# A change to a kernel

A Trainium2 kernel in raw Bass. Each change is traced through the code before it is run; then its result is given, and at the end why.

## The inputs

From the reference program:

~~~python
kernel_name = 'mk_gnn_ffn_d1_gnn_r32_7d39a7'
_drawn_inputs = setup_inputs
def setup_inputs(seed: int=0):
    np.random.seed(seed)
    _w = jnp.asarray
    def _rec_inputs():
        import jax
        import jax.numpy as jnp
        _gk = jax.random.key(seed)
        x = -0.0002117 + 1 * jax.random.normal(jax.random.fold_in(_gk, 1), (3125, 256), jnp.float32)
        src = jax.random.randint(jax.random.fold_in(_gk, 2), (50000,), 0, 3125, jnp.int32)
        dst = jax.random.randint(jax.random.fold_in(_gk, 3), (50000,), 0, 3125, jnp.int32)
        _o = jnp.argsort(dst, stable=True)
        src = src[_o]
        dst = dst[_o]
        return (x, src, dst)
    x, src, dst = _rec_inputs()
    def _L0_gnn_setup():
        import jax, jax.numpy as jnp
        import numpy as np
        N_NODES = 3125
        N_EDGES = 100000
        D = 256
        key = jax.random.key(seed)
        ks = jax.random.split(key, 6)
        x = jax.random.normal(ks[0], (N_NODES, D), dtype=jnp.float32)
        edge_src = jax.random.randint(ks[1], (N_EDGES,), 0, N_NODES, dtype=jnp.int32)
        edge_dst = jax.random.randint(ks[2], (N_EDGES,), 0, N_NODES, dtype=jnp.int32)
        w = jnp.ones((1,), dtype=jnp.float32) * 3.0
        W1 = jax.random.normal(ks[3], (64, D), dtype=jnp.float32) * 0.05
        W2 = jax.random.normal(ks[4], (32, 64), dtype=jnp.float32) * 0.1
        W3 = jax.random.normal(ks[5], (D, 32), dtype=jnp.float32) * 0.1
        return {'x': x, 'edge_src': edge_src, 'edge_dst': edge_dst, 'w': w, 'W1': W1, 'W2': W2, 'W3': W3}
    _L0_gnn_all = _L0_gnn_setup()
    _L0_gnn_in = {k: v for k, v in _L0_gnn_all.items() if k in ('w', 'W1', 'W2', 'W3')}
    del _L0_gnn_all
    def _L0_ffn_setup():
        import jax, jax.numpy as jnp
        import numpy as np
        TOP_K = 2
        key = jax.random.key(seed)
        ks = jax.random.split(key, 4)
        B, L, D, H, E = (8, 128, 256, 1024, 8)
        s = 0.02
        return {'x': jax.random.normal(ks[0], (B, L, D), jnp.float32), 'Wg': jax.random.normal(ks[1], (D, E), jnp.float32) * s, 'bg': jnp.zeros((E,), jnp.float32), 'W1': jax.random.normal(ks[2], (E, D, H), jnp.float32) * s, 'b1': jnp.zeros((E, H), jnp.float32), 'W2': jax.random.normal(ks[3], (E, H, D), jnp.float32) * s, 'b2': jnp.zeros((E, D), jnp.float32)}
    _L0_ffn_all = _L0_ffn_setup()
    _L0_ffn_in = {k: v for k, v in _L0_ffn_all.items() if k in ('Wg', 'bg', 'W1', 'b1', 'W2', 'b2')}
    del _L0_ffn_all
    return {'x': x, 'src': src, 'dst': dst, 'L0_gnn_w': _L0_gnn_in['w'], 'L0_gnn_W1': _L0_gnn_in['W1'], 'L0_gnn_W2': _L0_gnn_in['W2'], 'L0_gnn_W3': _L0_gnn_in['W3'], 'L0_ffn_Wg': _L0_ffn_in['Wg'], 'L0_ffn_bg': _L0_ffn_in['bg'], 'L0_ffn_W1': _L0_ffn_in['W1'], 'L0_ffn_b1': _L0_ffn_in['b1'], 'L0_ffn_W2': _L0_ffn_in['W2'], 'L0_ffn_b2': _L0_ffn_in['b2']}
def setup_inputs(seed=0):
    import zlib
    import numpy as np
    out = dict(_drawn_inputs(seed))
    spreads = {'L0_ffn_bg': (0.0, 0.328), 'L0_ffn_b1': (0.0, 0.633), 'L0_ffn_b2': (0.0, 0.1)}
    factors = {}
    for name, (base, spread) in spreads.items():
        noise = np.random.default_rng([zlib.crc32(name.encode()), seed]).standard_normal(out[name].shape)
        drawn = base * np.exp(spread * noise) if base else spread * noise
        out[name] = jnp.asarray(drawn.astype(out[name].dtype))
    for name, factor in factors.items():
        out[name] = (out[name] * factor).astype(out[name].dtype)
    return out
~~~

## The kernel

This version passes the check below. Parts that the changes do not touch are left out, as marked.

~~~python
import math
from contextlib import ExitStack
import concourse.bass as bass
from concourse import mybir
P = 128
NODES, D, EDGES = 3125, 256, 50000
F1, F2 = 64, 32
EXPERTS, HID, TOPK = 8, 1024, 2
TILES = -(-NODES // P)
ROWS = TILES * P
TAIL = NODES - (TILES - 1) * P
# ... lines 12 to 24 stand in the diff
GAP_RING = 4
# ... lines 26 to 32 stand in the diff
CHUNK = 1024
CHUNKS = 2 * EXPERTS * D * HID // (P * CHUNK)
HALF = CHUNK // 2
# ... lines 36 to 38 left out
Z_SCALE, X_SCALE, W_SCALE, H_SCALE = 2.0**5, 2.0**11, 2.0**8, 2.0**4
PADDED_POSITION = 65536.0
def gnn_moe(nc, x, src, dst, w, w1gT, w2gT, w3gT, wg, bg, weights, b1, b2, out):
    fp32, fp16, i32 = mybir.dt.float32, mybir.dt.float16, mybir.dt.int32
    ALU, ACT, AX = mybir.AluOpType, mybir.ActivationFunctionType, mybir.AxisListType
    z_table = nc.dram_tensor("z_table", (ROWS, P), fp16).ap()
    x_table = nc.dram_tensor("x_table", (ROWS + P, 2 * D), fp16).ap()
    ctx = ExitStack()
    with ctx:
        def sb(name, shape, dt=fp32):
            return ctx.enter_context(nc.sbuf_tensor(name, shape, dt))
        def sem(name):
            return ctx.enter_context(nc.semaphore(name))
        w_hi = sb("w_hi", [P, CHUNKS * 1024], fp16)
        w_lo = sb("w_lo", [P, CHUNKS * 1024], fp16)
        shared = sb("shared", [P, EXPERTS * HID])
        z_ring = shared[:, 0:Z_SLOTS * P // 2].bitcast(fp16)
        hot = shared[:, Z_SLOTS * P // 2:(Z_SLOTS + HOT_RING) * P // 2].bitcast(fp16).rearrange(
# ... lines 57 to 77 stand in the diff
            return spare[:, a:a + n]
        def sort_tiles(cols):
            blocks, pairs = TILES, cols + TILES - 1
            at = dict(
                is_block=sort_part(blocks * cols // 2).bitcast(fp16),
                running=sort_part(blocks * cols // 2 + 1).bitcast(fp16),
                low=sort_part(PERM_RING * P // 2).bitcast(fp16).rearrange("p (r n) -> p r n", r=PERM_RING),
                high=sort_part(PERM_RING * (cols + pairs) // 2).bitcast(fp16).rearrange("p (r n) -> p r n", r=PERM_RING),
                gap=sort_part(GAP_RING * pairs // 2).bitcast(fp16).rearrange("p (r n) -> p r n", r=GAP_RING),
                past=sort_part(pairs // 2).bitcast(fp16))
            for name in ("block_i", "place_i", "tile_i"):
                at[name] = sort_part(cols).bitcast(i32)
            for name in ("block", "base", "in_block", "to", "low_f", "tile_f", "less_pair"):
                at[name] = sort_part(cols)
# ... lines 92 to 101 stand in the diff
        xn2T = [a.rearrange("p (j d) -> p j d", j=GROUP)
                for a in (shared[:, TILES * D:(TILES + GROUP) * D],
# ... lines 104 to 111 stand in the diff
        w3_parts = sb("w3_parts", [3 * F2, D], fp16)
        wgate = sb("wgate", [P, 2, EXPERTS])
        bg_rep = sb("bg_rep", [P, EXPERTS])
        w_rep = sb("w_rep", [P, 1])
        ident = sb("ident", [P, P])
        ident16 = sb("ident16", [P, P], fp16)
        w_ident = sb("w_ident", [P, P])
        fold = sb("fold", [P, F1])
        zero16 = sb("zero16", [P, P], fp16)
# ... lines 121 to 131 left out
        rstd = sb("rstd", [P, TILES])
        nmr = sb("nmr", [P, TILES])
# ... lines 134 to 158 left out
        SLOT_COLS = 5
# ... lines 160 to 172 left out
        before = rows_flat[:, P:2 * P]
# ... lines 174 to 183 left out
        h_hi, h_lo, hT_hi, hT_lo = halves[0:2], halves[2:4], halves[4:6], halves[6:8]
        x_rows = [xs_flat[:, 4 * HID:4 * HID + D].bitcast(fp16), z_flat[:, HID + D:HID + 2 * D].bitcast(fp16)]
        assert 4 * HID + D <= TILES * D - EXPERTS * D
# ... lines 187 to 192 stand in the diff
        ps_ends = ps[0:TILES, 7 * BANK + 260:7 * BANK + 261]
        ps_path = ps[0:1, 7 * BANK + 264:7 * BANK + 264 + P]
        ps_idle = ps[:, 6 * BANK:7 * BANK]
        ps_u = ps[0:F1, 0:GROUP * P]
# ... lines 197 to 199 left out
        ps_count = ps[:, 0:2 * TE]
        ps_slot = ps[:, BANK:BANK + 2 * SLOT_TILES]
        ps_hid = ps[:, 0:HID]
# ... lines 203 to 212 stand in the diff
            "h_lo_ok y_ps y_a_ok y_ok y_scattered "
        ).split()}
        held = {e.engine: sem(f"held{n}") for n, e in enumerate((nc.gpsimd, nc.vector))}
        z_in = [sem(f"z_in{j}") for j in range(Z_SEMS)]
# ... lines 217 to 220 left out
        x_in = [sem(f"x_in{g}") for g in range(GROUPS)]
        x1_stored = [sem(f"x1_stored{g}") for g in range(GROUPS)]
        table_z = z_table.rearrange("(i p) c -> p i c", p=P)
        table_x = x_table.rearrange("(i p) c -> p i c", p=P)
# ... lines 225 to 233 stand in the diff
            return ap.rearrange("p (o k) -> p o k", o=1).broadcast_to([P, n, ap.shape[1]])
        def bcast_in(ap, n):
            return ap.rearrange("p (k o) -> p k o", o=1).broadcast_to([P, ap.shape[1], n])
        def peeled(eng, n):
            yield 0
            with eng.Fori(1, n) as i:
                yield i
        def freed(eng, name, n):
            if not (isinstance(n, int) and n <= 0):
                eng.wait_ge(S[name], n)
        def hold(eng):
            eng.sem_inc(held[eng.engine], 1)
# ... lines 246 to 251 stand in the diff
            for g in range(GROUPS):
                tiles = slice(g * GROUP, min((g + 1) * GROUP, full))
                sp.dma_start(xs[:, tiles, :], x[tiles.start * P:tiles.stop * P, :].rearrange(
# ... lines 255 to 261 stand in the diff
            sp.dma_start(wgate[:, :, :], wg.rearrange("(c p) e -> p c e", p=P)).then_inc(S["params_in"], 16)
            sp.dma_start(bg_rep[:, :], bg.rearrange("(o e) -> o e", o=1).broadcast_to([P, EXPERTS])).then_inc(S["params_in"], 16)
            sp.dma_start(w_rep[:, :], w.rearrange("(o e) -> o e", o=1).broadcast_to([P, 1])).then_inc(S["params_in"], 16)
            with sp.Fori(0, GROUPS) as g:
                sp.wait_ge(S["z_lo"], g + 1)
                sp.dma_start(table_z[:, bass.ds(g * GROUP, GROUP), :],
                             z_tab[:, bass.ds(g * GROUP, GROUP), :]).then_inc(S["z_stored"], 16)
            for s in range(2):
                sp.dma_start(stage[:, s, :], wflat[0, :, s * HALF:(s + 1) * HALF]).then_inc(w_in[s], 16)
# ... lines 271 to 281 left out
            for g in range(GROUPS):
                group = slice(g * GROUP, (g + 1) * GROUP)
# ... lines 284 to 303 left out
        def _(pool):
# ... lines 305 to 323 left out
            pool.wait_ge(S["const_chain"], 15)
            select(fold[:, :], ALU.not_equal, 1.0, -F1, [[-1, F1]], 1)
            imprecise = dict(allow_small_or_imprecise_dtypes=True)
            for ap, pattern, base, mult in (
# ... lines 328 to 333 stand in the diff
                (row_iota[:, :], [[0, TOPK], [P, TILES]], 1, 1),
# ... lines 335 to 358 stand in the diff
            pool.iota(lo_iota, pattern=[[1, P]], base=0, channel_multiplier=0, **imprecise).then_inc(S["const2"], 1)
            pool.wait_ge(S["const2"], 2)
            pool.affine_select(out=before, in_=before, compare_op=ALU.is_gt, fill=0.0, base=0,
                               pattern=[[1, P]], channel_multiplier=-1).then_inc(S["const2"], 1)
            pool.sem_inc(S["values_ok"], 4)
            with pool.Fori(0, TOPK * TILES // (2 * SLOT_COLS)) as i:
                for s in range(2):
                    cols = bass.ds(i * (2 * SLOT_COLS) + s * SLOT_COLS, SLOT_COLS)
# ... lines 367 to 374 left out
            def gather(t):
                if t > 1:
                    pool.wait_ge(S["tok_ps"], t - 1)
                pool.indirect_dma_start(
                    out=x_rows[t % 2], out_offset=None, in_=x_table,
                    in_offset=bass.IndirectOffsetOnAxis(ap=slot_row[:, t:t + 1], axis=0)).then_inc(tok_in[t % 2], 16)
            def scatter(t):
# ... lines 382 to 384 left out
                pool.indirect_dma_start(
                    out=out, out_offset=bass.IndirectOffsetOnAxis(ap=slot_row[:, t:t + 1], axis=0),
                    in_=y_b, in_offset=None, compute_op=ALU.add).then_inc(S["y_scattered"], 16)
# ... lines 388 to 393 left out
        @block.vector
        def _(dve):
            dve.memset(xs[:, full:TILES, :], 0.0).then_inc(S["zeros"], 1)
# ... lines 397 to 402 stand in the diff
                    dve.bn_stats(bn[:, i, :], xs[:, i, :]).then_inc(S[n_stats], 1)
                dve.wait_ge(S[n_stats], (g + 1) * GROUP)
                for i in range(g * GROUP, (g + 1) * GROUP):
                    dve.bn_aggr(mv[:, i, :], bn[:, i, :]).then_inc(S[n_aggr], 1)
            def scales(batches, b, n_std, n_rstd, n_nmr):
                part = batches[b]
                dve.wait_ge(S[n_std], b + 1)
                dve.reciprocal(rstd[:, part], std[:, part]).then_inc(S[n_rstd], 1)
                dve.wait_ge(S[n_rstd], b + 1)
# ... lines 412 to 423 stand in the diff
            def z_halves(g):
# ... lines 425 to 432 stand in the diff
                                  ALU.subtract).then_inc(S["z_lo"], 1)
            chained = [0]
            def sort_step(ins):
# ... lines 436 to 438 left out
            def rank(c):
                at, cols, pairs = sorts[c], COLS[c], PAIRS[c]
# ... lines 441 to 474 left out
                dve.scalar_tensor_tensor(at["less_pair"], at["tile_f"], -1.0, at["block"],
                                         ALU.mult, ALU.subtract).then_inc(S["ranked"], 1)
                dve.wait_ge(S["lanes_ok"], 2 * c + 1)
                dve.wait_ge(S["paths_ps"], c + 1)
                if c > 1:
                    dve.wait_ge(S["pair_done"], FIRST_PAIR[c - 1])
                path = ps_path[:, 0:pairs]
                dve.tensor_scalar(paths[:, 0, c % 2, 0:pairs], path, float(P), None, ALU.mult).then_inc(S["paths_ok"], 1)
                dve.scalar_tensor_tensor(paths[:, 1, c % 2, 0:pairs], path, float(-P), iota128[0:1, 0:pairs],
# ... lines 484 to 490 stand in the diff
                dve.tensor_scalar(at["low"][:, slot], iota0[:, :], at["low_f"][:, one], None, ALU.is_equal)
                dve.tensor_scalar(high[:, 0:cols], iota1[:, 0:cols], at["tile_f"][:, one], at["to"][:, one],
# ... lines 493 to 499 stand in the diff
                                ps_perm[:, cols:cols + PAIRS[c]]).then_inc(S["lanes_ok"], 1)
            def one_hot(c, i):
                n = FIRST_PAIR[c] + i
                if n >= HOT_RING:
# ... lines 504 to 548 stand in the diff
                dve.wait_ge(S["lanes_ok"], 2 * c + 2)
                for i in range(PAIRS[c]):
                    if c + 1 < SORTS:
                        for j in share(i, PAIRS[c], COLS[c + 1], AHEAD):
                            permute(c + 1, j)
# ... lines 554 to 562 stand in the diff
            def low_h2(g):
                low = slice(F2, 2 * F2)
                dve.wait_ge(S["h2_hi"], g + 1)
                dve.scalar_tensor_tensor(hid2T[low, :], ps_h2[low, :], 0.0, hid2T[low, :],
                                         ALU.max, ALU.subtract).then_inc(S["h2_ok"], 1)
            def x1_rows(g):
                rows = xs[:, g * GROUP:(g + 1) * GROUP, :].rearrange("p j d -> p (j d)")
                dve.wait_ge(S["h3_sb_ok"], g + 1)
                dve.tensor_tensor(rows, h3_sb[g % 2], rows, ALU.add).then_inc(S["x1_ok"], 1)
                dve.wait_ge(S["x1_ok"], g + 1)
                stats(g, ("stats2", "aggr2"))
            def x_low(g):
                group = slice(g * GROUP, (g + 1) * GROUP)
# ... lines 576 to 706 left out
            tile(TURNS - 1, 0)
            tile(TURNS - 1, 1, last=True)
            add_b2(SLOT_TILES - 2)
# ... lines 710 to 715 stand in the diff
            def load_table(function):
                act.activation(unread[:, :], eps_t[:, :], function).then_inc(S["table_loaded"], 1)
            def deviations(part, n_aggr, n_std):
# ... lines 719 to 725 stand in the diff
                for j in range(GROUP):
                    act.wait_ge(S[n_ps], GROUP * g + (j + 1))
# ... lines 728 to 745 stand in the diff
                if j >= PERM_RING:
                    act.wait_ge(S["perm_done"], n + 1 - PERM_RING)
# ... lines 748 to 753 stand in the diff
            def rows(i):
                row = xs[:, i, :]
                act.activation(row, row, ACT.Identity, bias=nmr[:, i:i + 1], scale=rstd1[:, i:i + 1]).then_inc(S["xs_ok"], 1)
            gap(0, 0)
# ... lines 758 to 764 stand in the diff
                for i in range(PAIRS[c]):
# ... lines 766 to 777 stand in the diff
            act.wait_ge(S["w_lo_ok"], 2 * CHUNKS)
            def h3_rows(g):
                act.wait_ge(S["h3_ps"], g + 1)
                freed(act, "x1_ok", g - 1)
                act.activation(h3_sb[g % 2], ps_h3, ACT.Relu, scale=1.0 / (H_SCALE * W_SCALE)).then_inc(S["h3_sb_ok"], 1)
            for g in range(GROUPS):
                act.wait_ge(S["u_ps"], g + 1)
                freed(act, "h2_ps", g)
                act.activation(hid1T[0:F1, :], ps_u, ACT.Relu, scale=H_SCALE / Z_SCALE).then_inc(S["h1_ok"], 1)
# ... lines 787 to 793 left out
            for g in range(GROUPS):
                group = slice(g * GROUP, (g + 1) * GROUP)
# ... lines 796 to 829 left out
            weigh(SLOT_TILES - 1)
        @block.tensor
        def _(pe):
# ... lines 833 to 841 stand in the diff
                    pe.wait_ge(S[n_rows], GROUP * g + (j + 1))
                    freed(pe, n_sb, GROUP * g + (j + 1 - GROUP))
                    for c in range(2):
                        last = pe.transpose(ps_t[j][:, c * P:(c + 1) * P], rows[:, j, c * P:(c + 1) * P], ident[:, :])
                    last.then_inc(S[n_ps], 1)
            def z_product(g):
                freed(pe, "z_lo", g - 1)
                for j in range(GROUP):
                    pe.wait_ge(S["xnT_sb"], GROUP * g + (j + 1))
                    for c in range(2):
                        last = pe.matmul(ps_z[g % 2][:, j * F1:(j + 1) * F1], xnT[g % 2][:, j, c * P:(c + 1) * P],
                                         w1g[:, c, :], start=c == 0, stop=c == 1)
                last.then_inc(S["z_ps"], 1)
            def ranks(c):
                cols = COLS[c]
# ... lines 857 to 863 left out
            def path(c):
                pe.wait_ge(S["past_ok"], c + 1)
                pe.matmul(ps_path[:, 0:PAIRS[c]], ones16[0:TILES, 0:1], sorts[c]["past"][0:TILES, 0:PAIRS[c]],
# ... lines 867 to 874 stand in the diff
                          start=j == 0, stop=j == cols - 1).then_inc(S["perm_done"], 1)
            def pair_values(c, i, which, most):
                at = paths[:, which, c % 2, i:i + PAIR_LOADS]
# ... lines 878 to 880 left out
            def pair(c, i, block, tile):
                n = FIRST_PAIR[c] + i
                if i < COLS[c]:
                    t = FIRST_TILE[c] + i
                    pe.wait_ge(z_in[t % Z_SEMS], 16 * (t // Z_SEMS) + 16)
# ... lines 886 to 906 stand in the diff
                    path(c + 1)
                pe.wait_ge(S["paths_ok"], 2 * c + 2)
                for i in range(PAIRS[c]):
# ... lines 910 to 929 stand in the diff
                freed(pe, "h2_ok", g)
                pe.matmul(ps_h2[:, 0:BANK], w2g[:, :], hid1T[0:F1, 0:BANK], start=True, stop=True)
                pe.matmul(ps_h2[:, BANK:], w2g[:, :], hid1T[0:F1, BANK:], start=True, stop=True).then_inc(S["h2_ps"], 1)
            def widen(g):
                pe.wait_ge(S["h2_ok"], g + 1)
                freed(pe, "h3_sb_ok", g)
                for j in range(GROUP):
                    last = pe.matmul(ps_h3[:, j * D:(j + 1) * D], hid2T[0:3 * F2, j * P:(j + 1) * P], w3_parts[:, :],
# ... lines 938 to 948 left out
            def gates(g):
                for j in range(GROUP):
                    at = (g * GROUP + j) * EXPERTS
                    pe.wait_ge(S["xn2T_sb"], GROUP * g + (j + 1))
                    for c in range(2):
                        last = pe.matmul(ps_gate[:, at:at + EXPERTS], xn2T[g % 2][:, j, c * P:(c + 1) * P], wgate[:, c, :],
# ... lines 955 to 1066 left out
~~~

## The check

Each version is built for the chip and then run in the instruction-level simulator with its race detector on. The run must end, and the outputs must be finite and agree with the reference within bounds. A version can fail by a data race, a semaphore race, a deadlock, NaN or inf, wrong values, a read of memory that it has not written, or a refusal by the build. The simulator fills memory that was never written with NaN and refuses most reads of bytes that still belong to an earlier tile.

## Change 1, to the kernel above

~~~diff
--- before.py
+++ after.py
@@ -12,13 +12,18 @@
 GROUP = 5
 GROUPS = TILES // GROUP
 EDGE_TILES = 392
-COLS = (24, 48, 80, 80, 80, 80)
-FIRST_TILE = (0, 24, 72, 152, 232, 312)
-PAIRS = (48, 72, 104, 104, 104, 104)
-FIRST_PAIR = (0, 48, 120, 224, 328, 432, 536)
-HALVES = (3, 6, 12, 12, 12, 19)
+DENSE = 32
+DENSE_COLS = 1600
+DENSE_HOTS = 3
+COLS = (48, 64, 80, 84, 84)
+FIRST_TILE = (32, 80, 144, 224, 308)
+FIRST_SORTED = tuple(n - DENSE for n in FIRST_TILE)
+PAIRS = (72, 88, 104, 108, 108)
+FIRST_PAIR = (0, 72, 160, 264, 372, 480)
+HALVES = (0, 6, 14, 20, 24)
+LATE_HALVES = 10
 SORTS = len(COLS)
-Z_SLOTS = 80
+Z_SLOTS = 84
 Z_SEMS = 16
 HOT_RING = 16
 PERM_RING = 8
@@ -26,7 +31,8 @@
 PAIR_LOADS = 4
 AHEAD = 0.45
 HALVES_AHEAD = 0.8
-ROWS_WINDOW = 3
+DENSE_AHEAD = 0.7
+ROWS_WINDOW = 4
 BANK = 512
 SLOT_TILES = (TOPK * NODES + EXPERTS * (P - 1)) // P
 TURNS = SLOT_TILES // 2
@@ -57,21 +63,34 @@
             "p (r n) -> p r n", r=HOT_RING)
         iota0, iota128 = (shared[:, (Z_SLOTS + HOT_RING + n) * P // 2:(Z_SLOTS + HOT_RING + n + 1) * P // 2].bitcast(fp16)
                           for n in range(2))
-        paths = shared[0:1, (Z_SLOTS + HOT_RING + 2) * P // 2:].bitcast(i32).rearrange("o (w h i) -> o w h i", w=2, h=2)
+        taken = (Z_SLOTS + HOT_RING + 2) * P // 2
+        paths = shared[0:1, taken:taken + 4 * PAIRS[-1]].bitcast(i32).rearrange("o (w h i) -> o w h i", w=2, h=2)
+        taken += 4 * PAIRS[-1]
+        dense_rows = [shared[:, a:a + P // 2].bitcast(fp16)
+                      for a in range(taken, EXPERTS * HID - P // 2 + 1, P // 2)][:DENSE]
+        late = CHUNKS * 1024 - LATE_HALVES * HALF
+        dense_rows += [w_hi[:, a:a + P] for a in range(late, late + (DENSE - len(dense_rows)) * P, P)]
+        late += (DENSE - (EXPERTS * HID - taken) // (P // 2)) * P
+        dense_iota = w_hi[:, late:late + DENSE_COLS]
+        assert late + 2 * DENSE_COLS + 4 * DENSE <= CHUNKS * 1024
         agg_sb = shared[:, 0:ROWS]
         b1_rep = shared[:, :]
         xs = sb("xs", [P, TILES, D])
         z32 = sb("z32", [P, TILES, F1])
+        z32_16 = z32[:, :, :].rearrange("p i f -> p (i f)").bitcast(fp16)
+        dense_hot = [z32_16[:, 0:DENSE_COLS], z32_16[:, DENSE_COLS:2 * DENSE_COLS],
+                     w_hi[:, late + DENSE_COLS:late + 2 * DENSE_COLS]]
+        late += 2 * DENSE_COLS
+        dense_src = w_hi[:, late:late + 4 * DENSE].bitcast(fp32).rearrange("p (h n) -> p h n", h=2)
         stage = sb("stage", [P, 2, HALF])
-        lanes = sb("lanes", [P, FIRST_PAIR[SORTS]])
+        lanes = sb("lanes", [P, max(FIRST_PAIR[SORTS], 2 * D)])
         src_i = sb("src_i", [P, EDGE_TILES], i32)
         dst_i = sb("dst_i", [P, EDGE_TILES], i32)
         spare = w_lo[:, (CHUNKS - 16) * 1024:].bitcast(fp32)
-        xn = spare[:, 0:GROUP * D].rearrange("p (j d) -> p j d", j=GROUP)
-        xnT = [spare[:, n * GROUP * D:(n + 1) * GROUP * D].rearrange("p (j d) -> p j d", j=GROUP) for n in (1, 2)]
-        z_tab = spare[:, 3 * GROUP * D:3 * GROUP * D + TILES * F1].bitcast(fp16).rearrange(
+        xnT = [spare[:, n * GROUP * D:(n + 1) * GROUP * D].rearrange("p (j d) -> p j d", j=GROUP) for n in (0, 1)]
+        z_tab = spare[:, 2 * GROUP * D:2 * GROUP * D + TILES * F1].bitcast(fp16).rearrange(
             "p (i c) -> p i c", i=TILES)
-        free = [3 * GROUP * D + TILES * F1]
+        free = [2 * GROUP * D + TILES * F1]
         def sort_part(n):
             a = free[0]
             free[0] += n
@@ -92,10 +111,10 @@
             return at
         sorts = [sort_tiles(COLS[0])]
         free[0] = spare.shape[1] - HALVES[-1] * HALF // 2
-        sorts.append(sort_tiles(COLS[1]))
-        free[0] = spare.shape[1] - HALVES[-1] * HALF // 2
-        sorts += [sort_tiles(COLS[2])] * (SORTS - 2)
-        assert free[0] <= spare.shape[1]
+        for cols in COLS[1:]:
+            free[0] = spare.shape[1] - HALVES[-1] * HALF // 2
+            sorts.append(sort_tiles(cols))
+            assert free[0] <= spare.shape[1]
         assert sum(HALVES) == 2 * CHUNKS
         hid1T = shared[:, ROWS:ROWS + GROUP * P]
         x_tab = shared[:, 0:TILES * D].bitcast(fp16).rearrange("p (i c) -> p i c", i=TILES)
@@ -104,8 +123,6 @@
                           z32[:, :, :].rearrange("p i f -> p (i f)")[:, 0:GROUP * D])]
         hid2T = stage[:, :, :].rearrange("p s n -> p (s n)")[:, 0:GROUP * P // 2].bitcast(fp16)
         h3_sb = [shared[:, ROWS + GROUP * P + n * GROUP * D:ROWS + GROUP * P + (n + 1) * GROUP * D] for n in range(2)]
-        z_now = stage[:, :, :].rearrange("p s n -> p (s n)")[:, GROUP * P:GROUP * P + GROUP * F1].rearrange(
-            "p (j f) -> p j f", j=GROUP)
         w1g = sb("w1g", [P, 2, F1])
         w2g = sb("w2g", [F1, P])
         w3g = sb("w3g", [3 * F2, D])
@@ -187,6 +204,7 @@
         ps = ctx.enter_context(nc.psum_tensor("ps", [P, 8 * BANK], fp32))
         ps_t = [ps[:, j * BANK:j * BANK + D] for j in range(GROUP)]
         ps_z = [ps[:, b * BANK:b * BANK + GROUP * F1] for b in (5, 6)]
+        ps_sums = ps[:, 7 * BANK:7 * BANK + F1]
         ps_agg = ps[:, 0:ROWS]
         ps_perm = ps[:, 7 * BANK:7 * BANK + 232]
         ps_rank = ps[:, 7 * BANK + 232:7 * BANK + 232 + TILES]
@@ -203,10 +221,10 @@
         ps_xT = ps[:, 4 * BANK:4 * BANK + D].bitcast(fp16)
         ps_y = ps[:, 5 * BANK:5 * BANK + D]
         S = {n: sem(n) for n in (
-            "table_loaded w3_hi_ok w3_ok h2_hi h3_sb_ok z_now_ok const2 rstd1_ok zero_rows params_in edges_in consts zeros const_chain stats aggr std_ok rstd_ok nmr_ok xn_ok "
+            "table_loaded w3_hi_ok w3_ok h2_hi h3_sb_ok const2 rstd1_ok zero_rows params_in edges_in w1g_in sums_ps w1g_ok z_added consts zeros const_chain stats aggr std_ok rstd_ok nmr_ok "
             "xs_ok xnT_ps xnT_sb z_ps z32_ok z_hi z_lo z_stored wident_ok "
             "sort_chain scan_ok ranks_ps past_ok paths_ps paths_ok ranked gap_ok pair_in perm_in perm_done sorted_ok lanes_ok "
-            "hot_ok pair_done w_hi_ok w_lo_ok agg_copied u_ps h1_ok h2_ps h2_ok h3_ps x1_ok "
+            "dense_src_ok dense_ok dense_done hot_ok pair_done w_hi_ok w_lo_ok agg_copied u_ps h1_ok h2_ps h2_ok h3_ps x1_ok "
             "stats2 aggr2 std2_ok rstd2_ok nmr2_ok xn2_ok xn2T_ps xn2T_sb gates_ps x_hi x_lo "
             "x_stored chain exp_in exp_ok counts_in counts_ps lo_hot_ok values_ok hot_hi_ok slot_cols slots_ps "
             "tables_ok biases_in biases2_in tok_ps tok_sb hid_ps hb_ok gelu_ok h_hi_ok "
@@ -225,9 +243,9 @@
         table_x1 = out.rearrange("(i p) c -> p i c", p=P)
         wflat = weights.rearrange("(q p) n -> q p n", p=P)
         full = TILES - 1
-        BATCHES_1 = (slice(0, 3 * GROUP), slice(3 * GROUP, TILES))
+        BATCHES_1 = tuple(slice(g * GROUP, (g + 1) * GROUP) for g in range(GROUPS))
         BATCHES_2 = (slice(0, 3 * GROUP), slice(3 * GROUP, TILES))
-        PARAMS = 10
+        PARAMS = 9
         def zeros_wide(n):
             return zero16[:, 0:1].broadcast_to([P, n])
         def bcast(ap, n):
@@ -246,6 +264,16 @@
         def share(i, of, n, ahead=1.0):
             upto = lambda k: min(n, math.ceil(n * k / (of * ahead)))
             return range(upto(i), upto(i + 1))
+        def halves_at(c, i):
+            done = sum(HALVES[:c])
+            if c + 1 < SORTS:
+                return [done + n for n in share(i, PAIRS[c], HALVES[c], HALVES_AHEAD)]
+            early, first = HALVES[c] - LATE_HALVES, math.ceil(PAIRS[c] * DENSE_AHEAD) + 1
+            if i < first:
+                return [done + n for n in share(i, PAIRS[c], early, DENSE_AHEAD)]
+            return [done + early + n for n in share(i - first, PAIRS[c] - first, LATE_HALVES, 0.95)]
+        def dense_at(c, i):
+            return share(i, PAIRS[c], 2 * DENSE, DENSE_AHEAD) if c + 1 == SORTS else ()
         block = ctx.enter_context(nc.Block())
         @block.sync
         def _(sp):
@@ -255,7 +283,6 @@
                     "(i p) d -> p i d", p=P)).then_inc(x_in[g], 16)
             sp.wait_ge(S["zeros"], 1)
             sp.dma_start(xs[0:TAIL, full, :], x[full * P:NODES, :]).then_inc(x_in[GROUPS - 1], 16)
-            sp.dma_start(w1g[:, :, :], w1gT.rearrange("(c p) f -> p c f", p=P)).then_inc(S["params_in"], 16)
             for n in range(3):
                 sp.dma_start(w2g[:, n * F2:(n + 1) * F2], w2gT).then_inc(S["params_in"], 16)
                 sp.dma_start(w3g[n * F2:(n + 1) * F2, :], w3gT).then_inc(S["params_in"], 16)
@@ -328,6 +355,7 @@
                 (iota0[:, :], [[1, P]], 0, 0),
                 (iota1[:, :], [[1, P]], 1, 0),
                 (iota128[:, :], [[P, P]], 0, 0),
+                (dense_iota, [[1, DENSE_COLS]], 0, 0),
                 (block_less1[:, :], [[0, 1]], -1, 1),
                 (e_iota[:, :], [[1, EXPERTS]], -EXPERTS, 0),
                 (hi_iota[:, :], [[1, SLOT_TILES]], 0, 0),
@@ -335,24 +363,24 @@
                 (trash_iota[:, :], [[0, 1]], ROWS + 1, 1),
             ):
                 pool.iota(ap, pattern=pattern, base=base, channel_multiplier=mult, **imprecise).then_inc(S["const_chain"], 1)
-            pool.wait_ge(S["const_chain"], 24)
+            pool.wait_ge(S["const_chain"], 25)
             pool.sem_inc(S["consts"], 1)
+            def gather_z(n, rows):
+                if n >= Z_SEMS:
+                    pool.wait_ge(z_in[n % Z_SEMS], 16 * (n // Z_SEMS))
+                pool.indirect_dma_start(
+                    out=rows, out_offset=None, in_=z_table,
+                    in_offset=bass.IndirectOffsetOnAxis(ap=dst_i[:, n:n + 1], axis=0)).then_inc(z_in[n % Z_SEMS], 16)
+            pool.wait_ge(S["edges_in"], 32)
             pool.wait_ge(S["z_stored"], 16 * GROUPS)
+            for n in range(DENSE):
+                gather_z(n, dense_rows[n])
             for c in range(SORTS):
                 pool.wait_ge(S["sorted_ok"], c + 1)
                 for t in range(COLS[c]):
-                    n = FIRST_TILE[c] + t
                     if c > 0 and t % 8 == 0 and t < COLS[c - 1]:
                         pool.wait_ge(S["pair_done"], FIRST_PAIR[c - 1] + min(t + 8 + TILES - 1, PAIRS[c - 1]))
-                    if n >= Z_SEMS:
-                        pool.wait_ge(z_in[n % Z_SEMS], 16 * (n // Z_SEMS))
-                    pool.indirect_dma_start(
-                        out=z_ring[:, t * P:(t + 1) * P], out_offset=None, in_=z_table,
-                        in_offset=bass.IndirectOffsetOnAxis(ap=dst_i[:, n:n + 1], axis=0)).then_inc(z_in[n % Z_SEMS], 16)
-            pool.wait_ge(S["w_lo_ok"], 2 * CHUNKS)
-            for g in peeled(pool, GROUPS):
-                freed(pool, "u_ps", g)
-                pool.tensor_copy(z_now[:, :, :], z32[:, bass.ds(g * GROUP, GROUP), :]).then_inc(S["z_now_ok"], 1)
+                    gather_z(FIRST_TILE[c] + t, z_ring[:, t * P:(t + 1) * P])
             pool.wait_ge(S["pair_done"], FIRST_PAIR[SORTS])
             pool.memset(ones, 1.0).then_inc(S["const2"], 1)
             pool.memset(before, 1.0).then_inc(S["const2"], 1)
@@ -397,6 +425,7 @@
             dve.memset(eps_t[:, :], EPS).then_inc(S["zeros"], 1)
             dve.memset(w2g[:, 3 * F2:], 0.0).then_inc(S["zeros"], 1)
             dve.memset(zero16[:, :], 0.0).then_inc(S["zeros"], 1)
+            dve.memset(lanes[:, 0:P], 1.0).then_inc(S["zeros"], 1)
             def stats(g, names):
                 n_stats, n_aggr = names
                 for i in range(g * GROUP, (g + 1) * GROUP):
@@ -412,12 +441,12 @@
                 dve.scalar_tensor_tensor(nmr[:, part], mv[:, part, 0], -1.0, rstd[:, part],
                                          ALU.mult, ALU.mult).then_inc(S[n_nmr], 1)
                 dve.wait_ge(S[n_nmr], b + 1)
-            def normalize(g):
-                for j in range(GROUP):
-                    i = bass.ds(g * GROUP + j, 1)
-                    freed(dve, "xnT_ps", GROUP * g + (j + 1 - GROUP))
-                    dve.tensor_scalar(xn[:, j, :], xs[:, i, :].rearrange("p i d -> p (i d)"),
-                                      rstd[:, i], nmr[:, i], ALU.mult, ALU.add).then_inc(S["xn_ok"], 1)
+            def centre():
+                dve.wait_ge(S["w1g_in"], 16)
+                dve.wait_ge(S["sums_ps"], 1)
+                for c in range(2):
+                    dve.scalar_tensor_tensor(w1g[:, c, :], ps_sums, -1.0 / D, w1g[:, c, :],
+                                             ALU.mult, ALU.add).then_inc(S["w1g_ok"], 1)
             def x_stats(g):
                 dve.wait_ge(x_in[g], 32 if g == GROUPS - 1 else 16)
                 stats(g, ("stats", "aggr"))
@@ -425,8 +454,9 @@
                 group = slice(g * GROUP, (g + 1) * GROUP)
                 dve.wait_ge(S["z_ps"], g + 1)
                 pz = ps_z[g % 2].rearrange("p (j f) -> p j f", f=F1)
-                dve.tensor_scalar(z32[:, group, :], pz, Z_SCALE, None, ALU.mult).then_inc(S["z32_ok"], 1)
-                dve.tensor_scalar(z_tab[:, group, 0:F1], pz, Z_SCALE, None, ALU.mult).then_inc(S["z_hi"], 1)
+                by_row = bcast_in(rstd[:, group], F1)
+                dve.scalar_tensor_tensor(z32[:, group, :], pz, Z_SCALE, by_row, ALU.mult, ALU.mult).then_inc(S["z32_ok"], 1)
+                dve.scalar_tensor_tensor(z_tab[:, group, 0:F1], pz, Z_SCALE, by_row, ALU.mult, ALU.mult).then_inc(S["z_hi"], 1)
                 dve.wait_ge(S["z32_ok"], g + 1)
                 dve.wait_ge(S["z_hi"], g + 1)
                 dve.tensor_tensor(z_tab[:, group, F1:P], z32[:, group, :], z_tab[:, group, 0:F1],
@@ -484,7 +514,7 @@
                                          ALU.mult, ALU.add).then_inc(S["paths_ok"], 1)
             def permute(c, j):
                 at, cols = sorts[c], COLS[c]
-                n, slot, one = FIRST_TILE[c] + j, j % PERM_RING, slice(j, j + 1)
+                n, slot, one = FIRST_SORTED[c] + j, j % PERM_RING, slice(j, j + 1)
                 if j >= PERM_RING:
                     dve.wait_ge(S["perm_done"], n + 1 - PERM_RING)
                 high = at["high"][:, slot]
@@ -493,7 +523,7 @@
                                   ALU.is_equal, ALU.mult).then_inc(S["perm_in"], 1)
             def sorted_out(c):
                 cols, n = COLS[c], FIRST_TILE[c]
-                dve.wait_ge(S["perm_done"], n + cols)
+                dve.wait_ge(S["perm_done"], FIRST_SORTED[c] + cols)
                 dve.tensor_scalar(dst_i[:, n:n + cols], ps_perm[:, 0:cols], float(CENTER), None,
                                   ALU.add).then_inc(S["sorted_ok"], 1)
                 dve.tensor_copy(lanes[:, FIRST_PAIR[c]:FIRST_PAIR[c + 1]],
@@ -504,45 +534,53 @@
                     dve.wait_ge(S["pair_done"], n + 1 - HOT_RING)
                 dve.tensor_scalar(hot[:, n % HOT_RING, :], iota1[:, :], lanes[:, n:n + 1], None,
                                   ALU.is_equal).then_inc(S["hot_ok"], 1)
+            def dense_hots(k):
+                if k == 0:
+                    dve.wait_ge(S["z_added"], TILES)
+                if k >= DENSE_HOTS:
+                    dve.wait_ge(S["dense_done"], k + 1 - DENSE_HOTS)
+                dve.tensor_scalar(dense_hot[k % DENSE_HOTS], dense_iota, dense_src[:, k % 2, k // 2:k // 2 + 1], None,
+                                  ALU.is_equal).then_inc(S["dense_ok"], 1)
             def low_weights(n):
                 at = slice(n * HALF, (n + 1) * HALF)
                 dve.wait_ge(S["w_hi_ok"], n + 1)
                 dve.scalar_tensor_tensor(w_lo[:, at], stage[:, n % 2, :], W_SCALE, w_hi[:, at],
                                          ALU.mult, ALU.subtract).then_inc(S["w_lo_ok"], 1)
-            for g in range(3):
-                x_stats(g)
+            x_stats(0)
+            centre()
+            x_stats(1)
             scales(BATCHES_1, 0, "std_ok", "rstd_ok", "nmr_ok")
-            normalize(0)
-            normalize(1)
+            x_stats(2)
+            scales(BATCHES_1, 1, "std_ok", "rstd_ok", "nmr_ok")
+            z_halves(0)
             x_stats(3)
-            normalize(2)
-            z_halves(0)
+            scales(BATCHES_1, 2, "std_ok", "rstd_ok", "nmr_ok")
+            z_halves(1)
             x_stats(4)
-            scales(BATCHES_1, 1, "std_ok", "rstd_ok", "nmr_ok")
-            normalize(3)
-            z_halves(1)
-            normalize(4)
+            scales(BATCHES_1, 3, "std_ok", "rstd_ok", "nmr_ok")
+            z_halves(2)
+            scales(BATCHES_1, 4, "std_ok", "rstd_ok", "nmr_ok")
+            z_halves(3)
+            z_halves(4)
+            dve.wait_ge(S["params_in"], 16 * PARAMS)
             dve.wait_ge(S["edges_in"], 32)
             dve.wait_ge(S["consts"], 1)
-            z_halves(2)
+            dve.tensor_scalar(w_ident[:, :], ident[:, :], w_rep[:, 0:1], None, ALU.mult).then_inc(S["wident_ok"], 1)
             rank(0)
-            for j in range(PERM_RING):
-                permute(0, j)
-            z_halves(3)
-            z_halves(4)
-            for j in range(PERM_RING, COLS[0]):
+            for j in range(COLS[0]):
                 permute(0, j)
             sorted_out(0)
+            for h in range(2):
+                dve.tensor_scalar(dense_src[:, h, :], src_i[:, 0:DENSE], float(-h * DENSE_COLS), None,
+                                  ALU.add).then_inc(S["dense_src_ok"], 1)
             dve.tensor_scalar(rstd1[:, :], rstd[:, :], 1.0, None, ALU.add).then_inc(S["rstd1_ok"], 1)
-            dve.wait_ge(S["params_in"], 16 * PARAMS)
-            dve.tensor_scalar(w_ident[:, :], ident[:, :], w_rep[:, 0:1], None, ALU.mult).then_inc(S["wident_ok"], 1)
             dve.tensor_scalar(w3_parts[:, :], w3g[:, :], W_SCALE, None, ALU.mult).then_inc(S["w3_hi_ok"], 1)
             dve.wait_ge(S["w3_hi_ok"], 1)
             low = slice(2 * F2, 3 * F2)
             dve.scalar_tensor_tensor(w3_parts[low, :], w3g[low, :], W_SCALE, w3_parts[low, :],
                                      ALU.mult, ALU.subtract).then_inc(S["w3_ok"], 1)
             dve.wait_ge(S["z_stored"], 16 * GROUPS)
-            low_done = 0
+            dve.wait_ge(S["dense_src_ok"], 2)
             for c in range(SORTS):
                 if c + 1 < SORTS:
                     rank(c + 1)
@@ -554,9 +592,10 @@
                             if j == COLS[c + 1] - 1:
                                 sorted_out(c + 1)
                     one_hot(c, i)
-                    for n in share(i, PAIRS[c], HALVES[c], HALVES_AHEAD):
-                        low_weights(low_done + n)
-                low_done += HALVES[c]
+                    for k in dense_at(c, i):
+                        dense_hots(k)
+                    for n in halves_at(c, i):
+                        low_weights(n)
             half = 3 * BANK
             dve.wait_ge(S["pair_done"], FIRST_PAIR[SORTS])
             dve.tensor_copy(agg_sb[:, half:ROWS], ps_agg[:, half:ROWS]).then_inc(S["agg_copied"], 1)
@@ -710,6 +749,7 @@
             add_b2(SLOT_TILES - 1)
         @block.scalar
         def _(act):
+            act.dma_start(w1g[:, :, :], w1gT.rearrange("(c p) f -> p c f", p=P)).then_inc(S["w1g_in"], 16)
             act.dma_start(src_i[:, :], src).then_inc(S["edges_in"], 16)
             act.dma_start(dst_i[:, :], dst).then_inc(S["edges_in"], 16)
             act.wait_ge(S["zeros"], 4)
@@ -719,7 +759,6 @@
                 act.wait_ge(S[n_aggr], part.stop)
                 act.activation(std[:, part], mv[:, part, 1], ACT.Sqrt, bias=eps_t[:, 0:1]).then_inc(S[n_std], 1)
             load_table(ACT.Sqrt)
-            deviations(BATCHES_1[0], "aggr", "std_ok")
             def copy_transposed(g, target, names, buffers=1):
                 n_ps, n_sb, n_free = names
                 freed(act, n_free, g + 1 - buffers)
@@ -728,18 +767,17 @@
                     act.activation(target[:, j, :], ps_t[j], ACT.Copy).then_inc(S[n_sb], 1)
             for g in range(GROUPS):
                 copy_transposed(g, xnT[g % 2], ("xnT_ps", "xnT_sb", "z_ps"), 2)
-                if g == 2:
-                    deviations(BATCHES_1[1], "aggr", "std_ok")
+                deviations(BATCHES_1[g], "aggr", "std_ok")
             def gap(c, j):
                 at = sorts[c]
                 if j == 0:
                     act.wait_ge(S["ranked"], c + 1)
                 if j >= GAP_RING:
-                    act.wait_ge(S["pair_in"], FIRST_TILE[c] + j + 1 - GAP_RING)
+                    act.wait_ge(S["pair_in"], FIRST_SORTED[c] + j + 1 - GAP_RING)
                 act.activation(at["gap"][:, j % GAP_RING], iota1[:, 0:PAIRS[c]], ACT.Abs,
                                bias=at["less_pair"][:, j:j + 1]).then_inc(S["gap_ok"], 1)
             def pair_hot(c, j):
-                at, n = sorts[c], FIRST_TILE[c] + j
+                at, n = sorts[c], FIRST_SORTED[c] + j
                 if j + 1 < COLS[c]:
                     gap(c, j + 1)
                 act.wait_ge(S["gap_ok"], n + 1)
@@ -748,6 +786,8 @@
                 act.activation(at["high"][:, j % PERM_RING, COLS[c]:], at["gap"][:, j % GAP_RING], ACT.Relu,
                                bias=at["in_block"][:, j:j + 1], scale=float(-P)).then_inc(S["pair_in"], 1)
             def high_weights(n):
+                if n == 2 * CHUNKS - LATE_HALVES:
+                    act.wait_ge(S["dense_done"], 2 * DENSE)
                 act.wait_ge(w_in[n % 2], 16 * (n // 2) + 16)
                 act.activation(w_hi[:, n * HALF:(n + 1) * HALF], stage[:, n % 2, :], ACT.Copy,
                                scale=W_SCALE).then_inc(S["w_hi_ok"], 1)
@@ -758,7 +798,6 @@
             for j in range(COLS[0]):
                 pair_hot(0, j)
             act.wait_ge(S["rstd1_ok"], 1)
-            high_done = 0
             for c in range(SORTS):
                 if c + 1 < SORTS:
                     gap(c + 1, 0)
@@ -766,12 +805,11 @@
                     if c + 1 < SORTS:
                         for j in share(i, PAIRS[c], COLS[c + 1], AHEAD):
                             pair_hot(c + 1, j)
-                    for n in share(i, PAIRS[c], HALVES[c], HALVES_AHEAD):
-                        high_weights(high_done + n)
+                    for n in halves_at(c, i):
+                        high_weights(n)
                     if c == ROWS_WINDOW:
                         for n in share(i, PAIRS[c], TILES):
                             rows(n)
-                high_done += HALVES[c]
             half = 3 * BANK
             act.wait_ge(S["pair_done"], FIRST_PAIR[SORTS])
             act.activation(agg_sb[:, 0:half], ps_agg[:, 0:half], ACT.Copy).then_inc(S["agg_copied"], 1)
@@ -833,9 +871,20 @@
             def keep_busy(n):
                 with pe.Fori(0, n) as _i:
                     pe.matmul(ps_idle, zero16[:, 0:P], zeros_wide(BANK), start=True, stop=True)
-            pe.wait_ge(S["zeros"], 4)
-            keep_busy(26)
+            pe.wait_ge(S["zeros"], 5)
+            keep_busy(8)
+            pe.wait_ge(S["w1g_in"], 16)
+            for c in range(2):
+                last = pe.matmul(ps_sums, lanes[:, 0:P], w1g[:, c, :], start=c == 0, stop=c == 1)
+            last.then_inc(S["sums_ps"], 1)
             pe.wait_ge(S["consts"], 1)
+            def x_transposes(g):
+                pe.wait_ge(x_in[g], 32 if g == GROUPS - 1 else 16)
+                for j in range(GROUP):
+                    freed(pe, "xnT_sb", GROUP * g + (j + 1 - GROUP))
+                    for c in range(2):
+                        last = pe.transpose(ps_t[j][:, c * P:(c + 1) * P], xs[:, g * GROUP + j, c * P:(c + 1) * P], ident[:, :])
+                    last.then_inc(S["xnT_ps"], 1)
             def transposes(g, rows, names, banks=range(GROUP)):
                 n_rows, n_ps, n_sb = names
                 for j in banks:
@@ -867,8 +916,8 @@
                           start=True, stop=True).then_inc(S["paths_ps"], 1)
             def permute(c, j):
                 at, cols = sorts[c], COLS[c]
-                pe.wait_ge(S["perm_in"], FIRST_TILE[c] + j + 1)
-                pe.wait_ge(S["pair_in"], FIRST_TILE[c] + j + 1)
+                pe.wait_ge(S["perm_in"], FIRST_SORTED[c] + j + 1)
+                pe.wait_ge(S["pair_in"], FIRST_SORTED[c] + j + 1)
                 if j == 0:
                     pe.wait_ge(S["paths_ok"], 2 * c + 2)
                 pe.matmul(ps_perm[:, 0:cols + PAIRS[c]], at["low"][:, j % PERM_RING], at["high"][:, j % PERM_RING],
@@ -886,21 +935,35 @@
                 pe.wait_ge(S["hot_ok"], n + 1)
                 pe.matmul(ps_agg[:, bass.ds(block, P)], z_ring[:, bass.ds(tile, P)], hot[:, n % HOT_RING, :],
                           start=False, stop=False, skip_group_check=True).then_inc(S["pair_done"], 1)
-            transposes(0, xn, ("xn_ok", "xnT_ps", "xnT_sb"))
-            pe.wait_ge(S["params_in"], 16 * PARAMS)
+            def dense(k):
+                t, a = k // 2, k % 2 * DENSE_COLS
+                if k % 2 == 0:
+                    pe.wait_ge(z_in[t % Z_SEMS], 16 * (t // Z_SEMS) + 16)
+                pe.wait_ge(S["dense_ok"], k + 1)
+                cuts = [n for n in range(0, ROWS, BANK) if a < n < a + DENSE_COLS]
+                for b, e in zip([a] + cuts, cuts + [a + DENSE_COLS]):
+                    last = pe.matmul(ps_agg[:, b:e], dense_rows[t], dense_hot[k % DENSE_HOTS][:, b - a:e - a],
+                                     start=False, stop=False, skip_group_check=True)
+                last.then_inc(S["dense_done"], 1)
+            x_transposes(0)
+            pe.wait_ge(S["w1g_ok"], 2)
             for g in range(GROUPS - 1):
-                transposes(g + 1, xn, ("xn_ok", "xnT_ps", "xnT_sb"))
+                x_transposes(g + 1)
                 z_product(g)
+            z_product(GROUPS - 1)
+            pe.wait_ge(S["z_lo"], GROUPS)
+            for a in range(0, ROWS, BANK):
+                b = min(a + BANK, ROWS)
+                pe.matmul(ps_agg[:, a:b], zero16[:, 0:P], zeros_wide(b - a), start=True, stop=False,
+                          skip_group_check=True)
             ranks(0)
-            z_product(GROUPS - 1)
             path(0)
+            pe.wait_ge(S["wident_ok"], 1)
             for j in range(COLS[0]):
                 permute(0, j)
-            banks = [(a, min(a + BANK, ROWS)) for a in range(0, ROWS, BANK)]
-            pe.wait_ge(S["z_lo"], GROUPS)
-            for a, b in banks:
-                pe.matmul(ps_agg[:, a:b], zero16[:, 0:P], zeros_wide(b - a), start=True, stop=False,
-                          skip_group_check=True)
+                if j < TILES:
+                    pe.matmul(ps_agg[0:F1, j * P:(j + 1) * P], z32[:, j, :], w_ident[:, :], start=False, stop=False,
+                              skip_group_check=True).then_inc(S["z_added"], 1)
             for c in range(SORTS):
                 if c + 1 < SORTS:
                     ranks(c + 1)
@@ -910,20 +973,19 @@
                     if c + 1 < SORTS:
                         for j in share(i, PAIRS[c], COLS[c + 1], AHEAD):
                             permute(c + 1, j)
+                    for k in dense_at(c, i):
+                        dense(k)
                     if i % PAIR_LOADS == 0:
                         blocks = pair_values(c, i, 0, TILES - 1)
                         tiles = pair_values(c, i, 1, Z_SLOTS - 1)
                     pair(c, i, blocks[i % PAIR_LOADS], tiles[i % PAIR_LOADS])
-            pe.wait_ge(S["wident_ok"], 1)
             pe.wait_ge(S["w3_ok"], 1)
             pe.wait_ge(S["agg_copied"], 2)
             def fold_halves(g):
                 freed(pe, "h1_ok", g)
-                pe.wait_ge(S["z_now_ok"], g + 1)
-                for j in range(GROUP):
-                    pe.matmul(ps_u[:, j * P:(j + 1) * P], fold[:, :], agg_sb[:, bass.ds(g * GROUP * P + j * P, P)],
-                              start=True, stop=False)
-                    last = pe.matmul(ps_u[:, j * P:(j + 1) * P], z_now[:, j, :], w_ident[:, :], start=False, stop=True)
+                for a, n in ((0, BANK), (BANK, GROUP * P - BANK)):
+                    last = pe.matmul(ps_u[:, a:a + n], fold[:, :], agg_sb[:, bass.ds(g * GROUP * P + a, n)],
+                                     start=True, stop=True)
                 last.then_inc(S["u_ps"], 1)
             def middle(g):
                 pe.wait_ge(S["h1_ok"], g + 1)
~~~

### Trace

1. Hunks in order.
 - Constants: 32 dense tiles, five sorts, new COLS/PAIRS/HALVES, Z_SLOTS 84.
 - Buffers: `paths` gets a fixed size; `dense_rows`, `dense_iota`, `dense_hot`, `dense_src` are laid in `shared`, `z32` and the tail of `w_hi`; `xn` and `z_now` go; `xnT`, `z_tab` and the sort areas move.
 - PSUM and semaphores: `ps_sums` in bank 7; seven names added, two removed; PARAMS 9.
 - Helpers `halves_at`, `dense_at`. The `w1g` load moves to the ACT queue.
 - Pool: one more iota, dense gathers, the `z_now` copies and their waits dropped.
 - DVE: ones in `lanes`, `centre`, rstd applied in `z_halves`, `dense_hots`, new order.
 - ACT: deviations per group, FIRST_SORTED counts, a `dense_done` wait.
 - PE: column sums, transposes of raw `xs`, `dense`, z added into `ps_agg`, shorter `fold_halves`.

2. Constants. COLS sums to 360, and 360 + 32 = 392. PAIRS is COLS + 24 and FIRST_PAIR ends at 480. HALVES sums to 64 = 2 * CHUNKS, with CHUNKS 32. `cols + PAIRS` peaks at 192, under the 232 columns of `ps_perm`; 108 fits `ps_path`. All PAIRS divide by PAIR_LOADS.

3. Layout of `shared`. (84 + 16 + 2) * 64 = 6528; `paths` takes 432, to 6960. Rows start at 6960 + 64k up to 8128, so k is 0..18: 19 rows. The remaining 13 sit in `w_hi` from 32768 - 5120 = 27648 to 29312. The second `late` update computes 32 - 1232 // 64 = 13, which agrees. `dense_iota` is 29312..30912, the third hot 30912..32512, `dense_src` 32512..32640. No overlap, and the end is below 32768.

4. Layout of `spare` (8192 words). `xnT` 0..2560, `z_tab` 2560..4160, sort 0 is 600+601+512+480+144+36+480 = 2853, ending at 7013. Later sorts start at 8192 - 6144 = 2048; the 84-column one takes 4491, ending at 6539. Does a weight half overwrite a live sort? Halves 20..39 go during c=3, and half 39 ends at fp16 column 20480, word 2048 of `spare`, exactly where the sorts begin. Halves 40 and up go in c=4, after `sorted_out(4)` waited for all `perm_done`. Closed at the boundary. Sorts 1 to 4 now differ in layout, but `rank(c + 1)` is issued after `sorted_out(c)`, whose `perm_done` count requires every `perm_in` and `pair_in`. `rank(1)` also follows the DVE wait on `z_stored`, so `z_tab` is free.

5. Centering. `lanes[:, 0:P]` is set to 1.0 with the fifth `zeros` increment; PE waits for 5 and for `w1g_in`. `ps_sums` then holds the column sum of `w1g` on every partition, and `centre` subtracts sum / 256. Since x(w - mean w) = (x - mean x)w, multiplying by rstd in `z_halves` gives the former normalized product. Each instruction has one PSUM input. `centre` waits `sums_ps`, so PE has read `w1g` before it is changed; PE waits `w1g_ok` 2 before products, and bank 7 is not written meanwhile. Zero tail rows give z = 0.

6. Could the new order deadlock? `scales(0)` needs `std_ok` 1, hence ACT's copy of group 0, hence `x_transposes(0)`, which needs no `w1g_ok`. `scales(1)` needs `xnT_ps` 10, which follows `centre`, already issued. ACT copy 2 needs `z_ps` 1, from `z_product(0)` with no `z_lo` wait. `z_product(2)` needs `z_lo` 1 from `z_halves(0)`, issued before `scales(2)`. `z_product(4)` needs `z_lo` 3. Each `z_halves(g)` follows `scales(g)`. No cycle.

7. Parameters: six loads of w2g/w3g plus three make 9. Pool constants: one new iota, 24 to 25. 1599 is exact in fp16.

8. z into `ps_agg`. PE waits `z_lo` 5, so DVE has left `ps_z` and ACT the `ps_t` banks; zero matmuls with `start=True` cover banks 0 to 6 on all quadrants. By the Trainium skill's PSUM page, matmuls without the first flag then add where the bits are set. The z matmul writes rows 0:64, and `fold` adds rows f and f + 64, so z enters once. `w_ident` is awaited. COLS[0] is 48, so j < 25 emits all 25 tiles.

9. Dense path. Pool waits `edges_in` 32 and `z_stored`; gather n writes `dense_rows[n]` from raw `dst_i` columns 0..31, which `sorted_out` (from 32 up) never rewrites. Gather 16 waits 16 on `z_in[0]`, so one is in flight per semaphore; `dense(62)` wants tile 31 at 32, and `pair` for t=32 wants 48: consistent. `dense_hot[0]` and `[1]` reuse `z32`: `dense_hots(0)` waits `z_added` 25. `dense_hots(3)` waits `dense_done` 1, freeing slot 0. Cuts for a=0 are 512, 512, 512, 64; for a=1600 they are 448, 512, 512, 128; none crosses a bank. Source values minus 0 or 1600 match one of two halves exactly.

10. Late weights. In c=4, dense k runs 0..63 within i ≤ 75 (64 * 76 / 75.6 exceeds 64). Early halves 40..53 also end there; `first` = 77, and halves 54..63 follow, since ceil(310 / 29.45) caps at 10. ACT waits `dense_done` 64 before half 54, whose first column is 27648. At that point PE's dense work needs only DVE work whose halves are at most 53, already produced by ACT. No cycle, and every dense operand is consumed first.

11. Sort counters. `perm_in`, `pair_in`, `perm_done` use FIRST_SORTED on DVE, ACT and PE alike; `dst_i` and `z_in` use FIRST_TILE. Ring reuse: slot t serves pairs up to t + 24, and the gather for t..t+7 waits t + 32 pairs. COLS never shrinks, so no older window owns a slot.

12. Removed Pool block. Gone are the wait on `w_lo_ok` 64 and on `u_ps`, so the memsets of `ones` and `before` may run earlier, right after `pair_done` 480. Is anything still reading there? The line giving `rows_flat` its memory is left out; the retained `pair_done` wait covers every sort, ring and lane consumer. ACT still waits `w_lo_ok` 64 itself before `h1`, which orders reuse of `stage`.

13. `fold_halves` cuts 640 into 512 and 128, one bank each, after `agg_copied` 2.

14. Weighing: no printed line produces a fault. The riskiest new access is the late overwrite of `w_hi` from 27648, closed by `act.wait_ge(S["dense_done"], 2 * DENSE)`; the reuse of `z32` is closed by the `z_added` wait. Residual doubt rests on the earlier Pool memsets and unseen encodings of the edge arrays. A pass is expected.

Verdict before the run: it passes the check (chance of passing: 77 in 100).

### Result

The version passed the check. It also gave the right result on a Trainium2 chip.

## Why change 1 passed

A near version deadlocked:

~~~text
DeadlockException: Deadlock detected!
simulate(): machine quiescent with 29 timeline(s) still parked — deadlock:
  core 0 I-18740: parked on SemWait { wait: SyncWait { sync_type: semaphore, id: 150, ant_name: Some("w_lo_ok"), wait_mode: sem_ge_reg, wait_value: None, wait_reg: Some("SP_tmp_102") }, receive_overhead_ns: 0 }
  core 0 I-2881: parked on SemWait { wait: SyncWait { sync_type: semaphore, id: 141, ant_name: Some("perm_done"), wait_mode: sem_ge_imm, wait_value: Some(33), wait_reg: None }, receive_overhead_ns: 7 }
[cut]
~~~

From that version to this one:

~~~diff
--- before.py
+++ after.py
@@ -18,4 +18,5 @@
 COLS = (48, 64, 80, 84, 84)
 FIRST_TILE = (32, 80, 144, 224, 308)
+FIRST_SORTED = tuple(n - DENSE for n in FIRST_TILE)
 PAIRS = (72, 88, 104, 108, 108)
 FIRST_PAIR = (0, 72, 160, 264, 372, 480)
@@ -514,5 +515,5 @@
             def permute(c, j):
                 at, cols = sorts[c], COLS[c]
-                n, slot, one = FIRST_TILE[c] + j, j % PERM_RING, slice(j, j + 1)
+                n, slot, one = FIRST_SORTED[c] + j, j % PERM_RING, slice(j, j + 1)
                 if j >= PERM_RING:
                     dve.wait_ge(S["perm_done"], n + 1 - PERM_RING)
@@ -523,5 +524,5 @@
             def sorted_out(c):
                 cols, n = COLS[c], FIRST_TILE[c]
-                dve.wait_ge(S["perm_done"], n + cols)
+                dve.wait_ge(S["perm_done"], FIRST_SORTED[c] + cols)
                 dve.tensor_scalar(dst_i[:, n:n + cols], ps_perm[:, 0:cols], float(CENTER), None,
                                   ALU.add).then_inc(S["sorted_ok"], 1)
@@ -773,9 +774,9 @@
                     act.wait_ge(S["ranked"], c + 1)
                 if j >= GAP_RING:
-                    act.wait_ge(S["pair_in"], FIRST_TILE[c] + j + 1 - GAP_RING)
+                    act.wait_ge(S["pair_in"], FIRST_SORTED[c] + j + 1 - GAP_RING)
                 act.activation(at["gap"][:, j % GAP_RING], iota1[:, 0:PAIRS[c]], ACT.Abs,
                                bias=at["less_pair"][:, j:j + 1]).then_inc(S["gap_ok"], 1)
             def pair_hot(c, j):
-                at, n = sorts[c], FIRST_TILE[c] + j
+                at, n = sorts[c], FIRST_SORTED[c] + j
                 if j + 1 < COLS[c]:
                     gap(c, j + 1)
@@ -916,6 +917,6 @@
             def permute(c, j):
                 at, cols = sorts[c], COLS[c]
-                pe.wait_ge(S["perm_in"], FIRST_TILE[c] + j + 1)
-                pe.wait_ge(S["pair_in"], FIRST_TILE[c] + j + 1)
+                pe.wait_ge(S["perm_in"], FIRST_SORTED[c] + j + 1)
+                pe.wait_ge(S["pair_in"], FIRST_SORTED[c] + j + 1)
                 if j == 0:
                     pe.wait_ge(S["paths_ok"], 2 * c + 2)
~~~

The pass holds because sort counters and tile indices now start from different numbers. The first 32 tiles skip the sort, so `FIRST_TILE` begins at 32, while `perm_in`, `pair_in`, `perm_done` and `gap_ok` still begin at zero. `FIRST_SORTED = tuple(n - DENSE for n in FIRST_TILE)` gives (0, 48, 112, 192, 276), the number of columns sorted before each sort.

The near version used `FIRST_TILE` in these waits. In sort 0, DVE permute j=8 then waited for `perm_done` of 32 + 8 + 1 - 8 = 33, which is the wait in the message. DVE had raised `perm_in` to 8, and PE's first `permute` asked for 33. By the code, ACT's `pair_hot(0, 0)` likewise wanted `gap_ok` 33 after two gaps. None could advance. The parked `w_lo_ok` wait is likely a consequence, since the weight halves come after the sort.

In the passing version j=8 waits for 1, which PE's first permutation supplies. `dst_i` and `z_in` rightly keep `FIRST_TILE`, because the dense gathers do advance `z_in`. The deciding rule comes from the code: a wait threshold must count the increments that were actually issued. The version also gave the right result on the chip.

The trace in hindsight. The forecast was right. Step 11 decided it: "`perm_in`, `pair_in`, `perm_done` use FIRST_SORTED on DVE, ACT and PE alike", with `FIRST_TILE` kept for `dst_i` and `z_in`. It did not work out the 33 that the other offset would have demanded, and it left out `gap_ok`, which uses the same n in `pair_hot`. One clause of step 4 is false, without effect on the verdict: "Sorts 1 to 4 now differ in layout" does not hold for sorts 3 and 4, which both have 84 columns from word 2048; the ordering that step gives covers them too. Step 12 rested on left-out lines for the memory of `rows_flat`, and the edge encodings named in step 14 are unseen; the result settles both doubts for this run. Recounted: 19 + 13 dense rows, late halves from column 27648, sort areas from word 2048, `dense(62)` at `z_in` 32 and the first sorted `pair` at 48 all agree.

To carry over. When a change lets some tiles bypass a stage, check every wait on that stage's semaphores against the increments it still issues, and keep those counts apart from tile indices used for buffers and for semaphores the bypassing tiles do raise.
